# A change to a kernel

A Trainium2 kernel in raw Bass. Each change is traced through the code before it is run; then its result is given, and at the end why.

## The inputs

From the reference program:

~~~python
kernel_name = 'mk_lm_tower_d2_tok_ids1024_r4_724232'
~~~

The reference program's inputs, by name, type and shape:

~~~text
x: int32 [8, 256]
L0_tok_symbol_table: float32 [250, 256]
L0_tok_level_emb: float32 [4, 256]
L0_tok_prec_emb: float32 [7, 256]
L0_tok_scale_weights: float32 [5]
L0_tok_freq_adjust: float32 [128]
L0_tok_comb_weights: float32 [5]
L0_attn_w: float32 [256]
L0_attn_u: float32 [256]
L0_attn_mix_k: float32 [256]
L0_attn_mix_v: float32 [256]
L0_attn_mix_r: float32 [256]
L0_attn_Wk: float32 [256, 256]
L0_attn_Wv: float32 [256, 256]
L0_attn_Wr: float32 [256, 256]
L0_attn_Wo: float32 [256, 256]
L0_ffn_w1: float32 [1024, 256]
L0_ffn_conv_w: float32 [1024, 1, 3]
L0_ffn_conv_b: float32 [1024]
L0_ffn_w2: float32 [256, 1024]
L1_attn_w_attn: float32 [256, 768]
L1_attn_b_attn: float32 [768]
L1_attn_w_proj: float32 [256, 256]
L1_attn_b_proj: float32 [256]
L1_ffn_clip_x: float32 [1]
L1_ffn_clip_down: float32 [1]
L1_ffn_w_gate: float32 [704, 256]
L1_ffn_w_up: float32 [704, 256]
L1_ffn_w_down: float32 [256, 704]
~~~

## The kernel

This version passes the check below. Parts that the changes do not touch are left out, as marked.

~~~python
from contextlib import ExitStack
import numpy as np
import concourse.bass as bass
from concourse import mybir
F32, BF16, I32 = mybir.dt.float32, mybir.dt.bfloat16, mybir.dt.int32
ALU, ACT, AX = mybir.AluOpType, mybir.ActivationFunctionType, mybir.AxisListType
P = 128
B, S, D = 8, 256, 256
TT = S // P
DC = D // P
V = 250
HID, HC = 1024, 8
H, HD = 16, 16
SLOT = 32
QC = H * SLOT // P
FF, FC = 704, 6
CH = 4
NCAND = 8 * CH
ROWS = H * TT
FULL_NEWTON = 20
GROUPS = ((0, 10), (10, 16))
SUM_TOL = 2.0 ** -15
NEWTON = 4
MAGIC = 12582912.0
NEG = -1e30
EPS = 1e-5
ATTN_SCALE = 0.25
TWO_PI_HI, TWO_PI_MID, TWO_PI_LO = 6.28125, 0.0019350051879882812, 3.0199157663e-07
class Chain:
    def __init__(self, eng, sem):
        self.eng, self.sem, self.base, self.n, self.total = eng, sem, 0, 0, 0
    def enter(self, i, per, times):
        self.total += self.n
        self.base = self.total + i * per
        self.n, self.per, self.times = 0, per, times
    def at(self, base):
        self.base, self.n = base, 0
    def leave(self):
        assert self.n == self.per, (self.n, self.per)
        self.total += self.per * self.times
        self.base, self.n = self.total, 0
    def inc(self, ins):
        ins.then_inc(self.sem, 1)
        self.n += 1
    def sync(self):
        self.eng.wait_ge(self.sem, self.base + self.n)
    def step(self, ins):
        self.inc(ins)
        self.sync()
    def sync_apart(self, scratch):
        self.sync()
        self.inc(self.eng.memset(scratch, 0.0))
def tower(nc, d, out):
    ctx = ExitStack()
    with ctx:
        def sb(name, shape, dt=F32):
            return ctx.enter_context(nc.sbuf_tensor(name, shape, dt))
        def sem(name):
            return ctx.enter_context(nc.semaphore(name))
        bank = [ctx.enter_context(nc.psum_tensor(f"bank{i}", [P, 512], F32)) for i in range(8)]
        class Arena:
            def __init__(self, tensor):
                self.tensor, self.at = tensor, 0
            def take(self, shape, dt=F32):
                n = int(np.prod(shape))
                words = n if dt == F32 else n // 2
                ap = self.tensor[:, self.at:self.at + words]
                self.at += words
                assert self.at <= self.tensor.shape[1], self.at
                if dt != F32:
                    ap = ap.bitcast(dt)
                if len(shape) > 1:
                    names = " ".join(f"d{i}" for i in range(len(shape)))
                    ap = ap.rearrange(f"p ({names}) -> p {names}", **{f"d{i}": n for i, n in enumerate(shape)})
                return ap
            def back(self, at=0):
                self.at = at
        ident = sb("ident", [P, P])
        ident16 = sb("ident16", [P, P], BF16)
        mask = sb("mask", [P, P], BF16)
        iota = sb("iota", [P, 8])
        ones = sb("ones", [P, P])
        wait_scratch = sb("wait_scratch", [P, 16])
        neg_half = sb("neg_half", [P, TT])
        tok_room = sb("tok_room", [P, B * S])
        tok_bc = tok_room[:].bitcast(I32)
        small = sb("small", [P, 16])
        sym = sb("sym", [P, 2, D])
        lev = sb("lev", [4, D])
        prec = sb("prec", [7, D])
        prec_sel = sb("prec_sel", [7, V])
        tab = sb("tab", [P, 3, 3, D], BF16)
        freqs = sb("freqs", [P, 2, P])
        posn = sb("posn", [P, TT, D])
        tok8 = sb("tok8", [8, S], I32)
        oh_lv = sb("oh_lv", [4, B * S], BF16)
        cols = sb("cols", [P, 5, DC])
        wneg = sb("wneg", [P, DC])
        wkvr = sb("wkvr", [P, 4, DC, D])
        h = sb("h", [P, B * TT, D])
        h3 = sb("h3", [P, B * TT, D])
        xn4 = sb("xn4", [P, B * TT, D])
        work = sb("work", [P, 19872])
        room = Arena(work)
        stats = sb("stats", [P, TT, 6])
        mv = sb("mv", [P, TT, 2])
        veps = sb("veps", [P, TT])
        rstd = sb("rstd", [P, TT])
        xn = sb("xn", [P, TT, D])
        early = Arena(h3[:].rearrange("p a b -> p (a b)"))
        w1f = early.take([DC, HID])
        w2f = early.take([HC, D])
        early = Arena(xn4[:].rearrange("p a b -> p (a b)"))
        mask32 = early.take([P])
        wdf = sb("wdf", [P, DC, FC * P])
        TERNARY_AT = 12800
        room.back(TERNARY_AT)
        pe = room.take([5, TT, D])
        lv_row = room.take([B * S])[0:4, :]
        arg = early.take([TT, D])
        rnd = early.take([TT, D])
        early.back(P)
        taps = early.take([HC, 3, P])
        lv8 = h[0:8, 0:8, :]
        room.back()
        onehot = room.take([2, S], BF16)
        xT = room.take([DC, S + 1])
        xd = room.take([DC, S])
        xm = room.take([3, DC, S])
        o_s = room.take([DC, S + 1])
        p_s = room.take([DC, S + 1])
# ... lines 132 to 178 left out
        PT = room.take([4, 3 * P])
# ... lines 180 to 204 left out
        TB = 512
        xq4T = room.take([DC, TB], BF16)
        sg = room.take([3, TB])
        GATE_BANKS, UP_BANKS = (2, 3, 6), (4, 5, 7)
# ... lines 209 to 211 left out
        NTB = B * S // TB
# ... lines 213 to 324 left out
        LD_SMALL, LD_TOK, LD_MIX, LD_TERN, LD_ATT, LD_LATE = (16 * n for n in (6, 7, 2, 4, 9, 2))
# ... lines 326 to 372 left out
            def mixer_rsqrt(b):
                pool.wait_ge(a_var, b + 1)
                pool.tensor_tensor(rstd[:], veps[:], neg_half[:], ALU.pow).then_inc(a_rstd, 1)
            def ternary_rsqrt(b):
                pool.wait_ge(f_var, b + 1)
                pool.tensor_tensor(rstd_f[:], veps_f[:], neg_half[:], ALU.pow).then_inc(f_rstd, 1)
            def mixer_receptance(b):
                pool.wait_ge(a_xd, b + 1)
                pool.tensor_tensor(xm[:, 2], xd[:], cols[:, 4, :].unsqueeze(2).broadcast_to([P, DC, S]), ALU.mult)\
                    .then_inc(pool_chain, 1)
                pool.wait_ge(pool_chain, 2 * b + 1)
                pool.tensor_tensor(xm[:, 2], xm[:, 2], xT[:, :, 0:S], ALU.add).then_inc(a_mixr, 1)
            def mixer_denominator(b):
                pool.wait_ge(a_q, b + 1)
                pool.wait_ge(a_e[2], b + 1)
                pool.tensor_tensor(no[:], e3[:], q_s[:, :, 0:S], ALU.mult).then_inc(pool_chain, 1)
                pool.wait_ge(a_e[3], b + 1)
                pool.wait_ge(pool_chain, 2 * b + 2)
                pool.tensor_tensor(no[:], no[:], e4[:], ALU.add).then_inc(a_n, 1)
# ... lines 392 to 404 left out
            def attention(first):
                def rsqrt(n):
                    pool.wait_ge(g_var, n)
                    pool.tensor_tensor(rstd[:], veps[:], neg_half[:], ALU.pow).then_inc(g_rstd, 1)
                def residual(b, i):
                    pool.wait_ge(g_q, i + 1)
                    pool.tensor_tensor(h3[:, bass.ds(b * TT, TT), :], h[:, bass.ds(b * TT, TT), :],
                                       b_proj[:].unsqueeze(1).broadcast_to([P, TT, D]), ALU.add)\
                        .then_inc(g_pre, 1)
                def row_sums(i):
                    pool.wait_ge(g_ys, i * QC + QC)
                    pool.tensor_tensor(ysum, ysum, yT, ALU.add).then_inc(g_sum, 1)
                rsqrt(2 * first + 1)
                rsqrt(2 * first + 2)
                residual(0, first)
                with pool.Fori(0, B - 2) as b:
                    rsqrt(2 * b + (2 * first + 3))
                    residual(b + 1, b + (first + 1))
                    row_sums(b + first)
                    rsqrt(2 * b + (2 * first + 4))
                residual(B - 1, first + B - 1)
                row_sums(first + B - 2)
                rsqrt(2 * first + 2 * B - 1)
                row_sums(first + B - 1)
                rsqrt(2 * first + 2 * B)
# ... lines 430 to 439 left out
        def _(act):
# ... lines 441 to 449 left out
            def mixer_transposed(b):
                act.wait_ge(a_xT, b + 1)
                act.activation(xT[:, :, 1:S + 1], bank[1][:].rearrange("p (c s) -> p c s", c=DC),
                               ACT.Copy).then_inc(a_xTs, 1)
            def mixer_exponentials(b):
                for j, e in enumerate((e1, e2, e3, e4)):
                    act.wait_ge(a_t[j], b + 1)
                    act.activation(e[:], e[:], ACT.Exp).then_inc(a_e[j], 1)
                act.wait_ge(a_r, b + 1)
                act.activation(er[:], bank[3][:].rearrange("p (c s) -> p c s", c=DC), ACT.Exp,
                               scale=-1.0).then_inc(a_e[4], 1)
            def ternary_transposed(b):
                act.wait_ge(f_xqT, b + 1)
                act.activation(xqT[:], bank[7][:, 0:S].bitcast(BF16).rearrange("p (c s) -> p c s", c=DC),
                               ACT.Copy).then_inc(f_xqTs, 1)
                act.activation(dq_row[:], bank[7][:, S:2 * S], ACT.Copy).then_inc(f_dqr, 1)
            def silu(b):
                for m in range(HC):
                    if m % 2 == 0:
                        act.wait_ge(f_conv, b * 4 + (m // 2 + 1))
                    ins = act.activation(cv[:, m, :], bank[4 + m // 2][:, (m % 2) * S:(m % 2 + 1) * S], ACT.Silu,
                                         bias=conv[:, m, 3:4])
                ins.then_inc(f_silu, 1)
            def hidden_round(b):
                act.wait_ge(f_hs, b + 1)
                act.activation(cv[:], cv[:], ACT.Identity, bias=iota[:, 4:5]).then_inc(f_hr, 1)
# ... lines 476 to 495 left out
            def queries_keys(i):
                act.wait_ge(g_xT, i + 1)
                act.activation(xTg[:], bank[2][:].rearrange("p (c s) -> p c s", c=DC), ACT.Copy)\
                   .then_inc(g_xTs, 1)
                for first, ready, dst, scale, done in ((0, g_q, qT, ATTN_SCALE, g_qs), (2, g_k, kT_s, 1.0, g_ks)):
                    act.wait_ge(ready, i + 1)
                    for m in range(QC):
                        ins = act.activation(dst[:, m, :], bank[first + m // 2][:, (m % 2) * S:(m % 2 + 1) * S],
                                             ACT.Identity, bias=bqk[:, first // 2, m:m + 1], scale=scale)
                    ins.then_inc(done, 1)
            def scores(i, n):
                act.wait_ge(g_s, i * H + (n + 1))
                act.activation(z[:, n, :], bank[2 + n % 2][:, 0:3 * P], ACT.Copy).then_inc(g_z, 1)
            def weigh(i, n):
                act.wait_ge(g_tau, i * len(GROUPS) + (1 if n < GROUPS[0][1] else 2))
                if n >= 4:
                    act.wait_ge(g_pT, i * H + (n - 3))
                for t, lo, hi in ((0, 0, P), (1, P, 3 * P)):
                    ins = act.activation(weights[:, n % 4, lo:hi], z[:, n, lo:hi], ACT.Relu,
                                         bias=ntau[:, 2 * n + t:2 * n + t + 1])
                ins.then_inc(g_p, 1)
            def transposed(i, n):
                act.wait_ge(g_pT, i * H + (n + 1))
                act.activation(PT[:, n % 4, :], bank[n % 2][:, 0:3 * P], ACT.Copy).then_inc(g_pTs, 1)
            def outputs(i, m):
                if m == 0:
                    act.wait_ge(g_free, i + 1)
                    act.wait_ge(g_sum, i + 1)
                act.wait_ge(g_y, i * QC + (m + 1))
                act.activation(yT[:, m, :], bank[5 + m % 2][:, 0:S], ACT.Copy).then_inc(g_ys, 1)
# ... lines 526 to 540 left out
            def attention(first):
                if first == 0:
                    queries_keys(0)
                    silu(B - 1)
                    hidden_round(B - 1)
                else:
                    queries_keys(first)
                heads(first, None)
                with act.Fori(0, B - 1) as b:
                    queries_keys(b + (first + 1))
                    heads(b + (first + 1), b + first)
                heads(None, first + B - 1)
# ... lines 553 to 571 left out
        def _(pe_):
# ... lines 573 to 592 left out
            def mixer_transposes(b):
                pe_.wait_ge(a_xn, b + 1)
                for t in range(TT):
                    for c in range(DC):
                        mm = pe_.transpose(bank[1][:, c * S + t * P:c * S + (t + 1) * P],
                                           xn[:, t, c * P:(c + 1) * P], ident[:])
                mm.then_inc(a_xT, 1)
# ... lines 600 to 610 left out
            def mixer_output(b):
                pe_.wait_ge(a_rw, b + 1)
                for t in range(TT):
                    for c in range(DC):
                        mm = pe_.matmul(bank[0][:, t * D:(t + 1) * D], rw[:, c, t * P:(t + 1) * P],
                                        wkvr[:, 3, c, :], start=(c == 0), stop=(c == DC - 1))
                mm.then_inc(a_o, 1)
# ... lines 618 to 638 left out
            def convolution(b):
                for m in range(HC):
                    if m % 2 == 0:
                        pe_.wait_ge(f_deq, b * 4 + (m // 2 + 1))
                    for k in range(3):
                        mm = pe_.matmul(bank[4 + m // 2][:, (m % 2) * S:(m % 2 + 1) * S], taps[:, m, k, :],
                                        hidT[:, m, k:k + S], start=(k == 0), stop=(k == 2))
                    if m % 2:
                        mm.then_inc(f_conv, 1)
            def token_maxima(b):
                pe_.wait_ge(f_cmax, b + 1)
                for t in range(TT):
                    mm = pe_.transpose(bank[4][:, t * P:(t + 1) * P], cmax[:, t * P:(t + 1) * P], ident[:])
                mm.then_inc(f_cmaxT, 1)
            def token_scales(b):
                pe_.wait_ge(f_s2, b + 1)
                for t in range(TT):
                    mm = pe_.transpose(bank[5][:, t * P:(t + 1) * P],
                                       qscale[:, t:t + 1].broadcast_to([P, P]), ident[:])
                mm.then_inc(f_s2r, 1)
            def ternary_output(b):
                pe_.wait_ge(f_hq, b + 1)
                for t in range(TT):
                    for m in range(HC):
                        mm = pe_.matmul(bank[0][:, t * D:(t + 1) * D], hq[:, m, t * P:(t + 1) * P],
                                        w2q[:, m, :], start=(m == 0), stop=(m == HC - 1))
                mm.then_inc(f_o, 1)
            embedding(0)
            pe_.wait_ge(f_sum, 1)
            pe_.matmul(bank[7][:, 0:2], ones[:], wsum[:, 0:2], start=True, stop=True).then_inc(f_mean, 1)
            mixer_transposes(0)
            pe_.wait_ge(ld_mix, LD_MIX)
            mixer_projections(0)
            mixer_output(0)
            pe_.wait_ge(f_w, 1)
            pe_.wait_ge(f_taps, 1)
            embedding(1)
            ternary_transposes(0)
            mixer_transposes(1)
            def side_by_side(b, last):
                hidden(b)
                mixer_projections(b + 1)
                convolution(b)
                mixer_output(b + 1)
                token_maxima(b)
                token_scales(b)
                if not last:
                    embedding(b + 2)
                ternary_output(b)
                ternary_transposes(b + 1)
                if not last:
                    mixer_transposes(b + 2)
            with pe_.Fori(0, B - 2) as b:
                side_by_side(b, False)
            side_by_side(B - 2, True)
            hidden(B - 1)
            def queries_keys(i, behind):
                pe_.wait_ge(g_xn, i + 1)
                if behind:
                    pe_.wait_ge(g_z, i * H)
                for t in range(TT):
                    for c in range(DC):
                        mm = pe_.transpose(bank[2][:, c * S + t * P:c * S + (t + 1) * P],
                                           xn[:, t, c * P:(c + 1) * P], ident[:])
                mm.then_inc(g_xT, 1)
                pe_.wait_ge(g_xTs, i + 1)
                for j, done in ((0, g_q), (1, g_k)):
                    for m in range(QC):
                        for c in range(DC):
                            mm = pe_.matmul(bank[2 * j + m // 2][:, (m % 2) * S:(m % 2 + 1) * S],
                                            wqk[:, j, c, m * P:(m + 1) * P], xTg[:, c, :],
                                            start=(c == 0), stop=(c == DC - 1))
                    mm.then_inc(done, 1)
            def scores(i, n):
                if n == 0:
                    pe_.wait_ge(g_ks, i + 1)
                if n >= 2:
                    pe_.wait_ge(g_z, i * H + (n - 1))
                r, m, o = slice(SLOT * (n % 4), SLOT * (n % 4) + HD), n // 4, bank[2 + n % 2]
                pe_.matmul(o[:, 0:P], qT[r, m, 0:P], kT_s[r, m, 0:P], start=True, stop=False,
                           skip_group_check=True)
                pe_.matmul(o[:, P:3 * P], qT[r, m, P:2 * P], kT_s[r, m, :], start=False, stop=False,
                           skip_group_check=True)
                pe_.matmul(o[:, 0:P], ident16[:], mask[:], start=False, stop=False, skip_group_check=True)
                pe_.matmul(o[:, 2 * P:3 * P], ident16[:], mask[:], start=False, stop=True,
                           skip_group_check=True).then_inc(g_s, 1)
            def transposed(j, n):
                pe_.wait_ge(g_p, j * H + (n + 1))
                if n == 0:
                    pe_.wait_ge(g_qs, j + 1)
                for k in range(3):
                    mm = pe_.transpose(bank[n % 2][:, k * P:(k + 1) * P], weights[:, n % 4, k * P:(k + 1) * P],
                                       ident[:])
                mm.then_inc(g_pT, 1)
            def values(j, n):
                m = n // 4
                if n == 0:
                    pe_.wait_ge(g_vs, j + 1)
                if n % 4 == 0 and m >= 2:
                    pe_.wait_ge(g_ys, j * QC + (m - 1))
                pe_.wait_ge(g_pTs, j * H + (n + 1))
                o, pT = bank[5 + m % 2][SLOT * (n % 4):SLOT * (n % 4 + 1), 0:S], PT[:, n % 4, :]
                pe_.matmul(o, vA[:, 0, n * SLOT:(n + 1) * SLOT], pT[:, 0:2 * P], start=True, stop=False,
                           skip_group_check=True)
                mm = pe_.matmul(o[:, P:2 * P], vA[:, 1, n * SLOT:(n + 1) * SLOT], pT[:, 2 * P:3 * P],
                                start=False, stop=True, skip_group_check=True)
                if n % 4 == 3:
                    mm.then_inc(g_y, 1)
            def projection(j):
                pe_.wait_ge(g_ys, j * QC + QC)
                for t in range(TT):
                    for m in range(QC):
                        mm = pe_.matmul(bank[4][:, t * D:(t + 1) * D], yT[:, m, t * P:(t + 1) * P],
                                        wproj[:, m, :], start=(m == 0), stop=(m == QC - 1))
                mm.then_inc(g_o, 1)
            def new_values(i):
                for t in range(TT):
                    for c in range(DC):
                        mm = pe_.matmul(bank[7][:, t * D:(t + 1) * D], xTg[:, c, t * P:(t + 1) * P],
                                        wv[:, c, :], start=(c == 0), stop=(c == DC - 1))
                mm.then_inc(g_v, 1)
            TERNARY_OUTPUT = 7
            def attention(first):
                queries_keys(first, False)
                if first == 0:
                    convolution(B - 1)
                    token_maxima(B - 1)
                    token_scales(B - 1)
                new_values(first)
                for n in range(H):
                    scores(first, n)
                    if first == 0 and n == TERNARY_OUTPUT:
                        ternary_output(B - 1)
                if first == 0:
                    pe_.wait_ge(f_h, B)
                with pe_.Fori(0, B - 1) as b:
                    i, j = b + (first + 1), b + first
                    queries_keys(i, True)
                    pe_.wait_ge(g_vs, i)
                    new_values(i)
                    for n in range(H):
                        transposed(j, n)
                        scores(i, n)
                        if n >= 1:
                            values(j, n - 1)
                    values(j, H - 1)
                    projection(j)
                j = first + B - 1
                for n in range(H):
                    transposed(j, n)
                    if n >= 1:
                        values(j, n - 1)
                values(j, H - 1)
                projection(j)
            attention(0)
            pe_.wait_ge(w_q8, 1)
            for c in range(DC):
                for n in range(2 * FC):
                    pe_.transpose(bank[2 * c + n // 8][:].bitcast(BF16)[:, (n % 8) * P:(n % 8 + 1) * P],
                                  guq[:, n // FC, n % FC, c * P:(c + 1) * P], ident16[:])
                for n in range(FC):
                    at = (n % 4) * D + c * P
                    pe_.transpose(bank[5 + n // 4][:].bitcast(BF16)[:, at:at + P],
                                  wdq[:, c, n * P:(n + 1) * P], ident16[:])
                mm = pe_.transpose(bank[7][:, c * P:(c + 1) * P], ds[:, 0, c:c + 1].broadcast_to([P, P]),
                                   ident[:])
            mm.then_inc(w_q8T, 1)
            pe_.wait_ge(i_col, 1)
            pe_.transpose(bank[7][0:1, 0:P], glob[:, 3:4], ident[:]).then_inc(i_row, 1)
            pe_.wait_ge(g_flag, 1)
            redo = pe_.value_load(flag[0:1, 0:1], min_val=0, max_val=1)
            with pe_.If(redo > 0):
                attention(B)
            def turn(n):
                pe_.wait_ge(i_col, n + 1)
                pe_.transpose(bank[7][0:1, 0:P], glob[:, 3:4], ident[:]).then_inc(i_row, 1)
                pe_.wait_ge(i_max, n)
                pe_.matmul(bank[7][:, P:P + 1], ones[0:1, :], glob[0:1, 1:2], start=True, stop=True)\
                   .then_inc(i_all, 1)
            turn(1)
            def int8_transposes(tb):
                pe_.wait_ge(i_x, tb + 1)
                for t in range(4):
                    for c in range(DC):
                        mm = pe_.transpose(bank[c][:, t * P:(t + 1) * P], xr[:, t, c * P:(c + 1) * P],
                                           ident[:])
                mm.then_inc(i_xT, 1)
            def gate_up(tb, m):
                if m == 0:
                    pe_.wait_ge(i_xTs, tb + 1)
                if m >= 3:
                    pe_.wait_ge(i_gu, tb * FC + (m - 2))
                for k, (banks, done) in enumerate(((GATE_BANKS, i_g), (UP_BANKS, i_u))):
                    for c in range(DC):
                        mm = pe_.matmul(bank[banks[m % 3]][:],
                                        wguT[:, c, (k * FC + m) * P:(k * FC + m + 1) * P], xq4T[:, c, :],
                                        start=(c == 0), stop=(c == DC - 1))
                    mm.then_inc(done, 1)
            def gate_up_block(tb, last):
                gate_up(tb, 0)
                for m in range(1, FC):
                    if m == 2 and not last:
                        int8_transposes(tb + 1)
                    gate_up(tb, m)
            int8_transposes(0)
            with pe_.Fori(0, NTB - 1) as tb:
                gate_up_block(tb, False)
            gate_up_block(NTB - 1, True)
            turn(2)
            for tb in range(NTB):
                pe_.wait_ge(j_gq, tb + 1)
                for t in range(4):
                    for m in range(FC):
                        mm = pe_.matmul(bank[2 * tb + t // 2][:, (t % 2) * D:(t % 2 + 1) * D],
                                        gq[:, tb % 2, m, t * P:(t + 1) * P], wdT[:, m, :],
                                        start=(m == 0), stop=(m == FC - 1))
                mm.then_inc(j_o, 1)
        @block.vector
        def _(dve):
            c = Chain(dve, dve_chain)
            step, inc, sync = c.step, c.inc, c.sync
            waited = wait_scratch[:, 0:1]
            def mixer_tokens(b):
                tok = tok_bc[:, bass.ds(b * S, S)]
                inc(dve.tensor_scalar(onehot[:, 0, :], tok, iota[:, 0:1], None, ALU.is_equal))
                dve.tensor_scalar(onehot[:, 1, :], tok, iota[:, 1:2], None, ALU.is_equal).then_inc(a_onehot, 1)
            inc(dve.memset(ones[:], 1.0))
            inc(dve.memset(xT[:], 0.0))
            inc(dve.memset(p_s[:], 0.0))
            inc(dve.memset(q_s[:], 0.0))
            inc(dve.memset(o_s[:], NEG))
            inc(dve.memset(lv8[:, 7, :], 1.0))
# ... lines 871 to 964 left out
            def mixer_norm(b):
                dve.wait_ge(a_rstd, b + 1)
                for t in range(TT):
                    xn_ins = dve.tensor_scalar(xn[:, t, :], h[:, bass.ds(b * TT + t, 1), :], mv[:, t, 0:1],
                                               rstd[:, t:t + 1], ALU.subtract, ALU.mult)
                xn_ins.then_inc(a_xn, 1)
            def mixer_mix(b):
                dve.wait_ge(a_xTs, b + 1)
                dve.tensor_tensor(xd[:], xT[:, :, 1:S + 1], xT[:, :, 0:S], ALU.subtract).then_inc(a_xd, 1)
                dve.wait_ge(a_xd, b + 1)
                for j in (0, 1):
                    for m in range(DC):
                        mix = dve.scalar_tensor_tensor(xm[:, j, m, :], xd[:, m, :], cols[:, 2 + j, m:m + 1],
                                                       xT[:, m, 0:S], ALU.mult, ALU.add)
                mix.then_inc(a_mix, 1)
# ... lines 980 to 1012 left out
            def mixer_numerator(b):
                dve.wait_ge(a_q, b + 1)
                dve.wait_ge(a_e[2], b + 1)
                dve.wait_ge(a_e[3], b + 1)
                inc(dve.tensor_tensor(n1[:], e3[:], p_s[:, :, 0:S], ALU.mult))
                inc(dve.tensor_tensor(n2[:], e4[:], vT, ALU.mult))
                sync()
                inc(dve.tensor_tensor(n1[:], n1[:], n2[:], ALU.add))
            def mixer_gate(b):
                dve.wait_ge(a_n, b + 1)
                dve.wait_ge(a_e[4], b + 1)
                step(dve.scalar_tensor_tensor(no[:], er[:], 1.0, no[:], ALU.add, ALU.mult))
                step(dve.reciprocal(no[:], no[:]))
                dve.tensor_tensor(rw[:], n1[:], no[:], ALU.mult).then_inc(a_rw, 1)
            def mixer_residual(b):
                hb = h[:, bass.ds(b * TT, TT), :]
                dve.wait_ge(a_o, b + 1)
                inc(dve.tensor_tensor(hb, hb, bank[0][:].rearrange("p (t n) -> p t n", t=TT), ALU.add))
# ... lines 1031 to 1057 left out
            def hidden_scaled(b):
                dve.wait_ge(f_dqr, b + 1)
                for g in range(4):
                    dve.wait_ge(f_hid[g], b + 1)
                    deq = dve.tensor_tensor(hidT[:, 2 * g:2 * g + 2, 1:S + 1],
                                            bank[4 + g][:].rearrange("p (c s) -> p c s", c=2),
                                            dq_row[:].unsqueeze(1).broadcast_to([P, 2, S]), ALU.mult)
                    deq.then_inc(f_deq, 1)
            def hidden_maxima(b):
                dve.wait_ge(f_silu, b + 1)
                dve.tensor_reduce(cmax[:], cv[:].rearrange("p m s -> p s m"), AX.X, ALU.max,
                                  apply_absolute_value=True).then_inc(f_cmax, 1)
            def hidden_scales(b):
                dve.wait_ge(f_cmaxT, b + 1)
                step(dve.tensor_reduce(amax[:], bank[4][:, 0:S].rearrange("p (t s) -> p t s", t=TT), AX.X,
                                       ALU.max))
                step(dve.tensor_scalar(amax[:], amax[:], 1e-5, 1.0 / 127.0, ALU.max, ALU.mult))
                dve.reciprocal(qscale[:], amax[:]).then_inc(f_s2, 1)
                inc(dve.tensor_scalar(dq_h[:], amax[:], wsum[:, 3:4], None, ALU.mult))
            def hidden_rescale(b):
                dve.wait_ge(f_s2r, b + 1)
                dve.tensor_tensor(cv[:], cv[:], bank[5][:, 0:S].unsqueeze(1).broadcast_to([P, HC, S]),
                                  ALU.mult).then_inc(f_hs, 1)
            def hidden_quantise(b):
                dve.wait_ge(f_hr, b + 1)
                dve.tensor_scalar(hq[:], cv[:], MAGIC, 127.0, ALU.subtract, ALU.min).then_inc(f_hq, 1)
            def ternary_residual(b):
                dve.wait_ge(f_o, b + 1)
                for t in range(TT):
                    ht = h[:, bass.ds(b * TT + t, 1), :]
                    last = dve.scalar_tensor_tensor(ht, bank[0][:, t * D:(t + 1) * D], dq_h[:, t:t + 1], ht,
                                                    ALU.mult, ALU.add)
                last.then_inc(f_h, 1)
# ... lines 1091 to 1100 left out
            def ternary_weights(w, wq, j):
                step(dve.tensor_scalar(w[:], w[:], wsum[:, 4 + j:5 + j], MAGIC, ALU.mult, ALU.add))
                step(dve.tensor_scalar(w[:], w[:], MAGIC, 1.0, ALU.subtract, ALU.min))
                return dve.tensor_scalar(wq[:], w[:], -1.0, None, ALU.max)
# ... lines 1105 to 1107 left out
            mixer_numerator(0)
            mixer_gate(0)
            ternary_weights(w2f, w2q, 1).then_inc(f_w, 1)
            mixer_residual(0)
            ternary_stats(0)
            mixer_tokens(1)
            mixer_stats(1)
            ternary_quantise(0)
            mixer_norm(1)
            def side_by_side(b, last):
                mixer_mix(b + 1)
                hidden_scaled(b)
                mixer_exponents(b + 1)
                mixer_sums(b + 1)
                mixer_numerator(b + 1)
                if not last:
                    mixer_tokens(b + 2)
                mixer_gate(b + 1)
                hidden_maxima(b)
                hidden_scales(b)
                mixer_residual(b + 1)
                hidden_rescale(b)
                ternary_stats(b + 1)
                if not last:
                    mixer_stats(b + 2)
                hidden_quantise(b)
                ternary_quantise(b + 1)
                if not last:
                    mixer_norm(b + 2)
                ternary_residual(b)
            PER_AF = 37
            with dve.Fori(0, B - 2) as b:
                c.enter(b, PER_AF, B - 2)
                side_by_side(b, False)
                c.leave()
            side_by_side(B - 2, True)
            dve.wait_ge(ld_att, LD_ATT)
            inc(dve.tensor_scalar(bqk[:, 0, :], bqk[:, 0, :], ATTN_SCALE, None, ALU.mult))
            inc(dve.memset(vA, 0.0))
            sync()
            inc(dve.memset(vA.rearrange("p t (h n) -> p t h n", h=H)[:, :, :, HD], 1.0))
            inc(dve.tensor_copy(crow, inv_k[:, 0:1, :].broadcast_to([P, ROWS, 8])))
            inc(dve.tensor_copy(creset, inv_k[:, 1:2, :].broadcast_to([P, ROWS, 8])))
            inc(dve.memset(amax4[:], 0.0))
            dve.memset(wait_scratch[:, 10:11], 0.0).then_inc(g_free, 1)
            sync()
            flat = lambda ap: ap.rearrange("p a b -> p (a b)")
            def norm(c, src, dst, b, n, meanwhile=None):
                inc, sync = c.inc, c.sync
                for t in range(TT):
                    inc(dve.bn_stats(stats[:, t, :], src[:, bass.ds(b * TT + t, 1), :]))
                c.sync_apart(waited)
                for t in range(TT):
                    inc(dve.bn_aggr(mv[:, t, :], stats[:, t, :]))
                sync()
                dve.tensor_scalar(veps[:], mv[:, :, 1], EPS, None, ALU.add).then_inc(g_var, 1)
                if meanwhile:
                    meanwhile()
                dve.wait_ge(g_rstd, n)
                for t in range(TT):
                    ins = dve.tensor_scalar(dst(t), src[:, bass.ds(b * TT + t, 1), :], mv[:, t, 0:1],
                                            rstd[:, t:t + 1], ALU.subtract, ALU.mult)
                return ins
            PER_G = 11 + len(GROUPS) * (7 + 7 * NEWTON)
            newton = Chain(dve, newton_chain)
            STEPS_NEWTON = 13
            def full_rows(group, b):
                count = group[1] - group[0]
                with dve.Fori(0, FULL_NEWTON) as k:
                    with dve.Fori(0, count) as turn:
                        n = turn + group[0]
                        newton.at(((b * H + group[0]) * FULL_NEWTON + k * count + turn) * STEPS_NEWTON)
                        for t, lo, hi in ((0, 0, P), (1, P, 3 * P)):
                            zt = z[:, bass.ds(n, 1), lo:hi].rearrange("p a s -> p (a s)")
                            above, over_it = (flat(cdiff[:, v])[:, 0:hi - lo] for v in range(2))
                            tr = tau[:, bass.ds(2 * n + t, 1)]
                            newton.inc(dve.tensor_scalar(above, zt, tr, tr, ALU.max, ALU.subtract))
                            newton.step(dve.tensor_scalar(over_it, zt, tr, None, ALU.is_gt))
                            dve.tensor_reduce(tstep[:, 0, t:t + 1], above, AX.X, ALU.add)
                            newton.step(dve.tensor_reduce(tstep[:, 1, t:t + 1], over_it, AX.X, ALU.add))
                            newton.step(dve.reciprocal(tstep[:, 2, t:t + 1], tstep[:, 1, t:t + 1]))
                            newton.step(dve.scalar_tensor_tensor(tstep[:, 0, t:t + 1], tstep[:, 0, t:t + 1], 1.0,
                                                                 tstep[:, 2, t:t + 1], ALU.subtract, ALU.mult))
                            newton.step(dve.tensor_tensor(tr, tr, tstep[:, 0, t:t + 1], ALU.add))
                        newton.inc(dve.memset(waited, 0.0))
                        assert newton.n == STEPS_NEWTON
            def candidates(i, hd):
                if hd % 2 == 0:
                    dve.wait_ge(g_z, i * H + (hd + 2))
                    dve.memset(wait_scratch[:, hd // 2 + 1:hd // 2 + 2], 0.0)
                for part in range(TT * CH):
                    mx = candidates_of_part(hd, part)
                return mx
            def candidates_of_part(hd, part):
                t, j = part // CH, part % CH
                row = (z[:, hd, 0:P], z[:, hd, P:3 * P])[t]
                return dve.max(cand[:, TT * hd + t, 8 * j:8 * j + 8],
                               row.rearrange("p (k c) -> p c k", c=CH)[:, j, :])
            NEWTON_WAITS = 6
            BESIDE = (GROUPS[1][1] - GROUPS[1][0]) * TT * CH // (NEWTON * NEWTON_WAITS)
            def candidates_beside(i, k):
                for n in range(k * BESIDE, (k + 1) * BESIDE):
                    hd, part = GROUPS[1][0] + n // (TT * CH), n % (TT * CH)
                    if hd % 2 == 0 and part == 0:
                        dve.wait_ge(g_z, i * H + (hd + 2))
                        dve.memset(wait_scratch[:, hd // 2 + 1:hd // 2 + 2], 0.0)
                    mx = candidates_of_part(hd, part)
                return mx
            def residual_beside(c, b, i, n, k):
                hb = h3[:, bass.ds(b * TT, TT), :]
                if k == 7:
                    dve.wait_ge(g_pre, i + 1)
                    dve.wait_ge(g_o, i + 1)
                    c.inc(dve.tensor_tensor(hb, hb, bank[4][:].rearrange("p (t n) -> p t n", t=TT), ALU.add))
                elif k == 8:
                    dve.memset(wait_scratch[:, 10:11], 0.0).then_inc(g_free, 1)
                    for t in range(TT):
                        c.inc(dve.bn_stats(stats[:, t, :], h3[:, bass.ds(b * TT + t, 1), :]))
                elif k == 10:
                    for t in range(TT):
                        c.inc(dve.bn_aggr(mv[:, t, :], stats[:, t, :]))
                elif k == 12:
                    dve.tensor_scalar(veps[:], mv[:, :, 1], EPS, None, ALU.add).then_inc(g_var, 1)
                elif k == 16:
                    dve.wait_ge(g_rstd, n)
                    for t in range(TT):
                        ins = dve.tensor_scalar(xn4[:, bass.ds(b * TT + t, 1), :],
                                                h3[:, bass.ds(b * TT + t, 1), :], mv[:, t, 0:1],
                                                rstd[:, t:t + 1], ALU.subtract, ALU.mult)
                    c.inc(ins)
                elif k == 18:
                    dve.tensor_reduce(amax4[:, bass.ds(b, 1)], xn4[:, bass.ds(b * TT, TT), :], AX.XY,
                                      ALU.max, apply_absolute_value=True).then_inc(g_h, 1)
            def group_tau(c, group, b, i, general, rest=None):
                inc, sync = c.inc, c.sync
                beside = group == GROUPS[0] and not general
                count = [0]
                def step(ins):
                    inc(ins)
                    sync()
                def newton_step(ins):
                    inc(ins)
                    if beside:
                        mx = candidates_beside(i, count[0])
                        if count[0] == NEWTON * NEWTON_WAITS - 1:
                            inc(mx)
                    elif rest:
                        rest(count[0])
                    count[0] += 1
                    sync()
                rows = slice(TT * group[0], TT * group[1])
                cd, cs, tr = cand[:, rows], csum[:, rows], tau[:, rows]
                diff, ts = cdiff[:, :, rows], tstep[:, :, rows]
                parts = cd.rearrange("p r (c k) -> p r k c", c=CH)
                inc(dve.tensor_reduce(cs, parts, AX.X, ALU.add))
                inc(dve.tensor_reduce(ts[:, 0, :], parts[:, :, 0, :], AX.X, ALU.max))
                sync()
                step(dve.tensor_tensor_scan(flat(cs), flat(creset[:, rows]), flat(cs), 0.0, ALU.mult, ALU.add))
                step(dve.scalar_tensor_tensor(cs, cs, 1.0, crow[:, rows], ALU.subtract, ALU.mult))
                step(dve.tensor_reduce(tr, cs, AX.X, ALU.max))
                step(dve.scalar_tensor_tensor(tr, ts[:, 0, :], 1.0, tr, ALU.subtract, ALU.max))
                for _ in range(NEWTON):
                    newton_step(dve.tensor_tensor(diff[:, 0], cd, tr.unsqueeze(2).broadcast_to(list(cd.shape)),
                                                  ALU.subtract))
                    inc(dve.tensor_scalar(diff[:, 1], diff[:, 0], 0.0, None, ALU.is_gt))
                    newton_step(dve.tensor_scalar(diff[:, 0], diff[:, 0], 0.0, None, ALU.max))
                    newton_step(dve.tensor_reduce(ts[:, 0:2, :], diff, AX.X, ALU.add))
                    newton_step(dve.reciprocal(ts[:, 2, :], ts[:, 1, :]))
                    newton_step(dve.scalar_tensor_tensor(ts[:, 0, :], ts[:, 0, :], 1.0, ts[:, 2, :],
                                                         ALU.subtract, ALU.mult))
                    newton_step(dve.tensor_tensor(tr, tr, ts[:, 0, :], ALU.add))
                if general:
                    c.sync_apart(waited)
                    full_rows(group, b)
                dve.tensor_scalar(ntau[:, rows], tr, -1.0, None, ALU.mult).then_inc(g_tau, 1)
            def keep_values(i, behind):
                dve.wait_ge(g_v, i + 1)
                if behind:
                    dve.wait_ge(g_y, i * QC)
                for t in range(TT):
                    ins = dve.tensor_tensor(vA[:, t, :].rearrange("p (h n) -> p h n", h=H)[:, :, 0:HD],
                                            bank[7][:, t * D:(t + 1) * D].rearrange("p (h n) -> p h n", h=H),
                                            v_bias[:].rearrange("p (h n) -> p h n", h=H), ALU.add)
                ins.then_inc(g_vs, 1)
            def thresholds(c, b, i, n, behind, general, rest=None):
                step, inc, sync = c.step, c.inc, c.sync
                at = 0
                if n is not None:
                    at = 2
                    dve.wait_ge(g_xT, i + 1)
                    norm(c, h, lambda t: xn[:, t, :], b + 1, n,
                         lambda: [candidates(i, hd) for hd in range(at)]).then_inc(g_xn, 1)
                for group in GROUPS:
                    if group == GROUPS[0] or general:
                        for hd in range(max(group[0], at), group[1]):
                            mx = candidates(i, hd)
                        inc(mx)
                    if group[1] == H:
                        keep_values(i, behind)
                    sync()
                    group_tau(c, group, b, i, general, rest if group == GROUPS[1] and not general else None)
            def residual(c, b, i, n):
                dve.wait_ge(g_pre, i + 1)
                dve.wait_ge(g_o, i + 1)
                hb = h3[:, bass.ds(b * TT, TT), :]
                c.inc(dve.tensor_tensor(hb, hb, bank[4][:].rearrange("p (t n) -> p t n", t=TT), ALU.add))
                c.sync()
                dve.memset(wait_scratch[:, 10:11], 0.0).then_inc(g_free, 1)
                c.sync_apart(waited)
                c.inc(norm(c, h3, lambda t: xn4[:, bass.ds(b * TT + t, 1), :], b, n))
                c.sync()
                dve.tensor_reduce(amax4[:, bass.ds(b, 1)], xn4[:, bass.ds(b * TT, TT), :], AX.XY, ALU.max,
                                  apply_absolute_value=True).then_inc(g_h, 1)
            def int8_weights():
                dve.wait_ge(ld_late, LD_LATE)
                for k in range(2):
                    inc(dve.tensor_reduce(gus[:, k], wguf[k], AX.X, ALU.max, apply_absolute_value=True))
                step(dve.tensor_reduce(ds[:, 0, :], wdf[:], AX.X, ALU.max, apply_absolute_value=True))
                for scale, inverse in ((gus[:], guinv[:]), (ds[:, 0, :], ds[:, 1, :])):
                    step(dve.tensor_scalar(scale, scale, 1e-30, 1.0 / 127.0, ALU.max, ALU.mult))
                    step(dve.reciprocal(inverse, scale))
                for k in range(2):
                    for n in range(FC):
                        inc(dve.tensor_scalar(wguf[k][:, n, :], wguf[k][:, n, :], guinv[:, k, n:n + 1],
                                              MAGIC, ALU.mult, ALU.add))
                for m in range(DC):
                    inc(dve.tensor_scalar(wdf[:, m, :], wdf[:, m, :], ds[:, 1, m:m + 1], MAGIC,
                                          ALU.mult, ALU.add))
                sync()
                for k in range(2):
                    dve.tensor_scalar(guq[:, k], wguf[k], MAGIC, 127.0, ALU.subtract, ALU.min)
                dve.tensor_scalar(wdq, wdf[:], MAGIC, 127.0, ALU.subtract, ALU.min).then_inc(w_q8, 1)
            TERNARY_RESIDUAL = 7
            def attention(c, first, general):
                norm(c, h, lambda t: xn[:, t, :], 0, 2 * first + 1).then_inc(g_xn, 1)
                if general:
                    thresholds(c, 0, first, 2 * first + 2, False, True)
                else:
                    hidden_scaled(B - 1)
                    dve.wait_ge(g_xT, 1)
                    norm(c, h, lambda t: xn[:, t, :], 1, 2).then_inc(g_xn, 1)
                    hidden_maxima(B - 1)
                    hidden_scales(B - 1)
                    hidden_rescale(B - 1)
                    hidden_quantise(B - 1)
                    first_group, last_group = GROUPS
                    for hd in range(*first_group):
                        mx = candidates(0, hd)
                        if hd == TERNARY_RESIDUAL:
                            ternary_residual(B - 1)
                    inc(mx)
                    sync()
                    group_tau(c, first_group, 0, 0, False)
                    keep_values(0, False)
                    sync()
                    group_tau(c, last_group, 0, 0, False)
                    inc(dve.memset(ysum, 0.0))
                    sync()
                    dve.memset(wait_scratch[:, 11:12], 0.0).then_inc(g_sum, 1)
                turns = B - 2
                with dve.Fori(0, turns) as b:
                    c.enter(b, PER_G + (len(GROUPS) + 2 if general else 0), turns)
                    n_rest = 2 * b + (2 * first + 4)
                    thresholds(c, b + 1, b + (first + 1), 2 * b + (2 * first + 3), True, general,
                               lambda k: residual_beside(c, b, b + first, n_rest, k))
                    if general:
                        residual(c, b, b + first, n_rest)
                    c.leave()
                thresholds(c, B - 1, first + B - 1, None, True, general)
                residual(c, B - 2, first + B - 2, 2 * first + 2 * B - 1)
                if not general:
                    int8_weights()
                residual(c, B - 1, first + B - 1, 2 * first + 2 * B)
            attention(c, 0, False)
            dve.wait_ge(w_q8T, 1)
            for m in range(DC):
                inc(dve.tensor_copy(wguT[:, m, 0:8 * P], bank[2 * m][:].bitcast(BF16)))
                inc(dve.tensor_copy(wguT[:, m, 8 * P:12 * P], bank[2 * m + 1][:, 0:2 * P].bitcast(BF16)))
            inc(dve.tensor_copy(wdT[:, 0:4, :].rearrange("p a b -> p (a b)"), bank[5][:].bitcast(BF16)))
            inc(dve.tensor_copy(wdT[:, 4:6, :].rearrange("p a b -> p (a b)"), bank[6][:, 0:D].bitcast(BF16)))
            inc(dve.tensor_copy(ds_row[:], bank[7][:, 0:D]))
            sync()
            dve.wait_ge(g_sum, B + 1)
            step(dve.tensor_reduce(glob[:, 0:1], ysum, AX.XY, ALU.max))
            dve.tensor_tensor(glob[:, 3:4], glob[:, 0:1], iota[:, 2:3], ALU.mult).then_inc(i_col, 1)
            dve.wait_ge(i_row, 1)
            step(dve.tensor_reduce(glob[0:1, 1:2], bank[7][0:1, 0:P], AX.X, ALU.max))
            dve.tensor_scalar(flag[:], glob[0:1, 1:2], B + SUM_TOL, None, ALU.is_gt).then_inc(g_flag, 1)
            dve.wait_ge(g_flag, 1)
            redo = dve.value_load(flag[0:1, 0:1], min_val=0, max_val=1)
            again = Chain(dve, again_chain)
            with dve.If(redo > 0):
                attention(again, B, True)
            dve.wait_ge(clip_exp, 1)
            dve.wait_ge(g_h, B)
            step(dve.tensor_scalar(clips[:], clips[:], 1.0, None, ALU.add))
            step(dve.reciprocal(clips[:], clips[:]))
            step(dve.tensor_scalar(clips[:], clips[:], 1.0 / 127.0, None, ALU.mult))
            def everywhere(n, src):
                step(dve.tensor_reduce(glob[:, 0:1], src, AX.X, ALU.max))
                dve.tensor_copy(glob[:, 3:4], glob[:, 0:1]).then_inc(i_col, 1)
                dve.wait_ge(i_row, n + 1)
                dve.tensor_reduce(glob[0:1, 1:2], bank[7][0:1, 0:P], AX.X, ALU.max).then_inc(i_max, 1)
                dve.wait_ge(i_all, n)
                step(dve.tensor_copy(glob[:, 2:3], bank[7][:, P:P + 1]))
            everywhere(1, amax4[:, 0:B])
            step(dve.tensor_tensor(glob[:, 4:5], glob[:, 2:3], clips[:, 0:1], ALU.mult))
            step(dve.reciprocal(glob[:, 5:6], glob[:, 4:5]))
            step(dve.tensor_scalar(gusx[:], gus[:], glob[:, 4:5], None, ALU.mult))
            def int8_activations(c, tb):
                c.step(dve.tensor_scalar(xr, xn4[:, bass.ds(tb * 4, 4), :], glob[:, 5:6], 127.0, ALU.mult, ALU.min))
                dve.tensor_scalar(xr, xr, -128.0, MAGIC, ALU.max, ALU.add).then_inc(i_x, 1)
            def keep_transposed(tb):
                dve.wait_ge(i_xT, tb + 1)
                for m in range(DC):
                    ins = dve.tensor_scalar(xq4T[:, m, :], bank[m][:], MAGIC, None, ALU.subtract)
                ins.then_inc(i_xTs, 1)
            def gate(tb):
                for m in range(FC):
                    dve.wait_ge(i_u, tb * FC + (m + 1))
                    dve.wait_ge(i_sg, tb * FC + (m + 1))
                    dve.scalar_tensor_tensor(gated[:, m, bass.ds(tb * TB, TB)], bank[UP_BANKS[m % 3]][:],
                                             gusx[:, 1, m:m + 1], sg[:, m % 3, :], ALU.mult, ALU.mult)\
                       .then_inc(i_gu, 1)
            def gated_maximum(c, tb):
                dve.wait_ge(i_gu, tb * FC + FC)
                c.inc(dve.tensor_reduce(amax4[:, bass.ds(tb, 1)], gated[:, :, bass.ds(tb * TB, TB)], AX.XY,
                                        ALU.max, apply_absolute_value=True))
            int8_activations(c, 0)
            keep_transposed(0)
            int8_activations(c, 1)
            PER_I = 2
            with dve.Fori(0, NTB - 2) as tb:
                c.enter(tb, PER_I, NTB - 2)
                gate(tb)
                keep_transposed(tb + 1)
                gated_maximum(c, tb)
                int8_activations(c, tb + 2)
                c.leave()
            gate(NTB - 2)
            keep_transposed(NTB - 1)
            gated_maximum(c, NTB - 2)
            gate(NTB - 1)
# ... lines 1451 to 1477 left out
def _chunks(a, n=P):
    return np.ascontiguousarray(a.reshape(-1, n, a.shape[-1]).transpose(1, 0, 2))
# ... lines 1480 to 1507 left out
def _padded(a, axis, n=SLOT):
    a = np.moveaxis(a, axis, -1)
    out = np.zeros(a.shape[:-1] + (H, n), a.dtype)
    out[..., :HD] = a.reshape(a.shape[:-1] + (H, HD))
    return np.moveaxis(out.reshape(a.shape[:-1] + (H * n,)), -1, axis)
# ... lines 1513 to 1540 left out
def kernel(**inputs):
# ... lines 1542 to 1546 left out
    for name, a in {**_layout(host), **_constants()}.items():
        a = np.ascontiguousarray(a)
        arrays[f"in_{name}"] = a
        d[name] = nc.dram_tensor(f"in_{name}", a.shape, mybir.dt.from_np(a.dtype), kind="ExternalInput").ap()
    out = nc.dram_tensor("out_0", (B, S, D), F32, kind="ExternalOutput").ap()
# ... lines 1552 to 1555 left out
~~~

## The check

Each version is built for the chip and then run in the instruction-level simulator with its race detector on. The run must end, and the outputs must be finite and agree with the reference within bounds. A version can fail by a data race, a semaphore race, a deadlock, NaN or inf, wrong values, a read of memory that it has not written, or a refusal by the build. The simulator fills memory that was never written with NaN and refuses most reads of bytes that still belong to an earlier tile.

## Change 1, to the kernel above

~~~diff
--- before.py
+++ after.py
@@ -757,7 +757,7 @@
                         mm = pe_.matmul(bank[7][:, t * D:(t + 1) * D], xTg[:, c, t * P:(t + 1) * P],
                                         wv[:, c, :], start=(c == 0), stop=(c == DC - 1))
                 mm.then_inc(g_v, 1)
-            TERNARY_OUTPUT = 7
+            TERNARY_OUTPUT = 2
             def attention(first):
                 queries_keys(first, False)
                 if first == 0:
@@ -1215,27 +1215,27 @@
                 return mx
             def residual_beside(c, b, i, n, k):
                 hb = h3[:, bass.ds(b * TT, TT), :]
-                if k == 7:
+                if k == 3:
                     dve.wait_ge(g_pre, i + 1)
                     dve.wait_ge(g_o, i + 1)
                     c.inc(dve.tensor_tensor(hb, hb, bank[4][:].rearrange("p (t n) -> p t n", t=TT), ALU.add))
-                elif k == 8:
+                elif k == 4:
                     dve.memset(wait_scratch[:, 10:11], 0.0).then_inc(g_free, 1)
                     for t in range(TT):
                         c.inc(dve.bn_stats(stats[:, t, :], h3[:, bass.ds(b * TT + t, 1), :]))
-                elif k == 10:
+                elif k == 6:
                     for t in range(TT):
                         c.inc(dve.bn_aggr(mv[:, t, :], stats[:, t, :]))
-                elif k == 12:
+                elif k == 8:
                     dve.tensor_scalar(veps[:], mv[:, :, 1], EPS, None, ALU.add).then_inc(g_var, 1)
-                elif k == 16:
+                elif k == 13:
                     dve.wait_ge(g_rstd, n)
                     for t in range(TT):
                         ins = dve.tensor_scalar(xn4[:, bass.ds(b * TT + t, 1), :],
                                                 h3[:, bass.ds(b * TT + t, 1), :], mv[:, t, 0:1],
                                                 rstd[:, t:t + 1], ALU.subtract, ALU.mult)
                     c.inc(ins)
-                elif k == 18:
+                elif k == 15:
                     dve.tensor_reduce(amax4[:, bass.ds(b, 1)], xn4[:, bass.ds(b * TT, TT), :], AX.XY,
                                       ALU.max, apply_absolute_value=True).then_inc(g_h, 1)
             def group_tau(c, group, b, i, general, rest=None):
@@ -1337,7 +1337,7 @@
                 for k in range(2):
                     dve.tensor_scalar(guq[:, k], wguf[k], MAGIC, 127.0, ALU.subtract, ALU.min)
                 dve.tensor_scalar(wdq, wdf[:], MAGIC, 127.0, ALU.subtract, ALU.min).then_inc(w_q8, 1)
-            TERNARY_RESIDUAL = 7
+            TERNARY_RESIDUAL = 3
             def attention(c, first, general):
                 norm(c, h, lambda t: xn[:, t, :], 0, 2 * first + 1).then_inc(g_xn, 1)
                 if general:
~~~

### Trace

1. Hunks in order.
 - Hunk 1: `TERNARY_OUTPUT` 7 → 2. PE issues `ternary_output(B - 1)` (bank 0, `hq`, `w2q`, `f_hq`, `f_o`) after `scores(0, 2)`.
 - Hunk 2: `residual_beside` indices k 7, 8, 10, 12, 16, 18 → 3, 4, 6, 8, 13, 15. It touches `h3`, bank 4, `stats`, `mv`, `veps`, `rstd`, `xn4`, `amax4`, and `g_pre`, `g_o`, `g_free`, `g_var`, `g_rstd`, `g_h`.
 - Hunk 3: `TERNARY_RESIDUAL` 7 → 3. DVE issues `ternary_residual(B - 1)` (bank 0, `dq_h`, `h`, `f_o`, `f_h`) after the candidates of head 3.

2. Can the new PE position block? `ternary_output(7)` waits `f_hq` ≥ 8. That comes from `hidden_quantise(B - 1)` on DVE, issued before the first `candidates(0, hd)`, so it needs no `g_z`. It waits `f_hr`, which ACT gives in `hidden_round(B - 1)`, before `heads(first, None)`. The chain behind it (`f_silu`, `f_cmaxT`, `f_s2r`) rests on `convolution`, `token_maxima` and `token_scales`, all issued on PE before `new_values(0)`. No link goes through a score after head 2, so the wait is met.

3. Can hunk 3 close a cycle with hunk 1? DVE reaches head 2 and waits `g_z` ≥ 0 + 2 + 2 = 4, which needs `scores(0, 3)`. PE issues that after `ternary_output`, whose `f_hq` DVE has already given. `scores(0, 3)` waits `g_z` ≥ 2, from ACT copies of heads 0 and 1. ACT's score copies are in the left-out `heads`, but `scores(i, n)` waits only on `g_s`. Then DVE handles head 3 and waits `f_o` ≥ 8, from PE work issued before `scores(0, 3)`. Every arrow points backwards; there is no cycle.

4. Is bank 0 free at the earlier point? Its prior content is the query projection: `bank[2 * j + m // 2]` with j = 0 gives banks 0 and 1. ACT copies those into `qT`, then copies the keys and increments `g_ks`. `scores(0, 0)` waits `g_ks` ≥ 1, and PE is past that wait before `ternary_output`. The Trainium skill's page on PSUM says ScalarE is strict FIFO, so the key copy's completion covers the query copies. DVE reads bank 0 only after `f_o`.

5. Who writes bank 0 next? Scores 3 to 15 use `bank[2 + n % 2]`, banks 2 and 3. `transposed(j, 0)` writes bank 0, and the line before the loop, `pe_.wait_ge(f_h, B)`, still stands. With B = 8 that wait needs the last `ternary_residual`. So no TensorE write meets the DVE read.

6. Is `dq_h` safe to read earlier on DVE? It is written in `hidden_scales`, before `hidden_rescale`, whose `f_hs` goes through ACT to `f_hr`, which `hidden_quantise` waits for. VectorE runs in order, so the wait on `f_hr` covers `dq_h`; `f_o` adds another round trip. This does not depend on heads 4 to 7.

7. Does the earlier write of `h` batch 7 hit a reader? Before it, DVE normalises batches 0 and 1, and Pool's `residual(0, first)` reads batch 0. Batch 7 is read in later turns by `norm` and Pool's `residual(B - 1, ...)`; the latter waits `g_q` ≥ 8, from PE work after `f_h`. The order holds. The arena placement of `hq` is left out; moving its last read earlier cannot put it after a later writer.

8. For hunk 2, `newton_step` does `inc(ins)`, then `rest(count[0])`, then `sync()`. NEWTON = 4 with six steps gives k = 0..23, and all six new indices occur. An instruction counted by `c.inc` inside `rest` is therefore complete before the DVE issues the work of k + 1.

9. Running the chain:
 - k = 3: add into `h3`, counted, synced.
 - k = 4: `bn_stats` reads `h3`, counted, synced.
 - k = 6: `bn_aggr` reads `stats`, one further sync at k = 5 between.
 - k = 8: `veps` from `mv`, synced at k = 6; raises `g_var`.
 - k = 13: waits `g_rstd` ≥ n, writes `xn4`, counted, synced.
 - k = 15: reduces `xn4`, raises `g_h`.
 Each read follows its producer's sync.

10. Is the chain total changed? The counted instructions are 1 + 2 + 2 + 1 = 6 as before. `PER_G` = 11 + 2 · (7 + 28) = 81. Outside `rest`, norm gives 2 + 1 + 2 = 5; group 0 candidates 1; each `group_tau` 2 + 4 + 4 · 7 = 34, so 68; plus `inc(mx)` beside 1. That is 5 + 1 + 68 + 1 + 6 = 81, so `leave()` agrees.

11. Can the earlier wait on `g_o` at k = 3 hang? In turn b the current batch is i = b + 1 and the residual's is j = b. `keep_values(i, True)` has already waited `g_y` ≥ i·QC, so PE has finished all values of j. `projection(j)` needs `g_ys`, from ACT `outputs(j, m)`, whose `g_free` ≥ j + 1 is met: 1 initially, plus one per earlier residual. For b = 0 it is 1; for b = 3 it is 4; for b = 5 it is 6. Its `g_sum` is Pool's, plus the DVE's first increment. Between k = 3 and k = 7 DVE raised nothing for another engine, so an earlier wait withholds nothing.

12. Can `g_free` fire while bank 4 is still being read? The memset at k = 4 follows the sync of k = 3, which includes the add. PE's next `projection` follows `g_ys` of the next batch, and ACT's `outputs` at m = 0 waits `g_free`. Bank 4 is clean.

13. Do `veps`, `rstd`, `mv` and `stats` clash with the turn's own `norm`? That norm waited `g_rstd` ≥ 2b + 3 before writing `xn`, so Pool has finished with `veps`. Its reads of `mv` and `rstd` precede many DVE syncs. Pool's order is `rsqrt(2b+3)`, `residual`, `row_sums(b)`, `rsqrt(2b+4)`; the `g_ys` that `row_sums` needs is already implied by `g_o` at k = 3. So `g_rstd` at k = 13 arrives. The next turn's `veps` write follows that wait.

14. The steps beside k = 13 and 15 use `diff`, `ts` and `tr`, which the residual does not touch. The `general` path and the last two residuals use `residual`, not `residual_beside`, and are unaltered.

15. Weighing: no fault was found. The riskiest new access is the earlier write and read of bank 0, closed by `g_ks` before it and `pe_.wait_ge(f_h, B)` after it; the next is the compressed residual chain, closed by the sync after every `rest`. Forecast: the version should pass, with the left-out `heads` as the remaining doubt.

Verdict before the run: it passes the check (chance of passing: 94 in 100).

### Result

The version passed the check.

## Why change 1 passed

A near version deadlocked:

~~~text
DeadlockException: Deadlock detected!
simulate(): machine quiescent with 15 timeline(s) still parked — deadlock:
  The program has branches, so an instruction said to be still to come may never run.
  Core 0: PE is stuck at I-1802 (RegisterMove, just after kernel.py:723): f_h (Sem172) is 7 and must be >= 8. Everything found on this core that adds to 
~~~

From that version to this one:

~~~diff
--- before.py
+++ after.py
@@ -19,5 +19,5 @@
 ROWS = H * TT
 FULL_NEWTON = 20
-GROUPS = ((0, 7), (7, 16))
+GROUPS = ((0, 10), (10, 16))
 SUM_TOL = 2.0 ** -15
 NEWTON = 4
@@ -758,5 +758,5 @@
                                         wv[:, c, :], start=(c == 0), stop=(c == DC - 1))
                 mm.then_inc(g_v, 1)
-            TERNARY_OUTPUT = 7
+            TERNARY_OUTPUT = 2
             def attention(first):
                 queries_keys(first, False)
@@ -1216,18 +1216,18 @@
             def residual_beside(c, b, i, n, k):
                 hb = h3[:, bass.ds(b * TT, TT), :]
-                if k == 7:
+                if k == 3:
                     dve.wait_ge(g_pre, i + 1)
                     dve.wait_ge(g_o, i + 1)
                     c.inc(dve.tensor_tensor(hb, hb, bank[4][:].rearrange("p (t n) -> p t n", t=TT), ALU.add))
-                elif k == 8:
+                elif k == 4:
                     dve.memset(wait_scratch[:, 10:11], 0.0).then_inc(g_free, 1)
                     for t in range(TT):
                         c.inc(dve.bn_stats(stats[:, t, :], h3[:, bass.ds(b * TT + t, 1), :]))
-                elif k == 10:
+                elif k == 6:
                     for t in range(TT):
                         c.inc(dve.bn_aggr(mv[:, t, :], stats[:, t, :]))
-                elif k == 12:
+                elif k == 8:
                     dve.tensor_scalar(veps[:], mv[:, :, 1], EPS, None, ALU.add).then_inc(g_var, 1)
-                elif k == 16:
+                elif k == 13:
                     dve.wait_ge(g_rstd, n)
                     for t in range(TT):
@@ -1236,5 +1236,5 @@
                                                 rstd[:, t:t + 1], ALU.subtract, ALU.mult)
                     c.inc(ins)
-                elif k == 18:
+                elif k == 15:
                     dve.tensor_reduce(amax4[:, bass.ds(b, 1)], xn4[:, bass.ds(b * TT, TT), :], AX.XY,
                                       ALU.max, apply_absolute_value=True).then_inc(g_h, 1)
@@ -1338,5 +1338,5 @@
                     dve.tensor_scalar(guq[:, k], wguf[k], MAGIC, 127.0, ALU.subtract, ALU.min)
                 dve.tensor_scalar(wdq, wdf[:], MAGIC, 127.0, ALU.subtract, ALU.min).then_inc(w_q8, 1)
-            TERNARY_RESIDUAL = 7
+            TERNARY_RESIDUAL = 3
             def attention(c, first, general):
                 norm(c, h, lambda t: xn[:, t, :], 0, 2 * first + 1).then_inc(g_xn, 1)
~~~

The fragile place is the last `ternary_residual(B - 1)`. It is issued only inside `for hd in range(*first_group):` under `if hd == TERNARY_RESIDUAL:`, so the constant must be a head of the first group. Here `GROUPS[0]` is (0, 10) and 3 is one of heads 0 to 9. The call runs once, its `last.then_inc(f_h, 1)` brings `f_h` from 7 to 8, and `pe_.wait_ge(f_h, B)` opens. The kernel before the change was safe in the same way, since 7 < 10.

The near version paired `GROUPS = ((0, 7), (7, 16))` with `TERNARY_RESIDUAL = 7`. `range(0, 7)` ends at 6, so the call was never issued. The message says it: PE stuck with `f_h` at 7, needing 8. The deciding rule comes from the code; the message confirms it.

The new positions also agree with each other. PE issues `ternary_output(B - 1)` after `scores(0, 2)`, and DVE waits for `f_o` after head 3. The heads 2 and 3 candidates wait `g_z` ≥ 4, which needs `scores(0, 3)`, issued after an output whose `f_hq` DVE gave before any candidates. The moved k values all lie in 0 to 23, with a `sync()` after each.

The trace in hindsight. The forecast was right. Steps 3 and 5 decided it: the head 3 ordering, and `pe_.wait_ge(f_h, B)` still being met. Step 5 names the wrong next writer of bank 0: inside the loop `queries_keys(i, True)` writes banks 0 and 1 before `transposed(j, 0)` does. Its conclusion holds, because that call also comes after `pe_.wait_ge(f_h, B)`. Recounted: `PER_G` is 11 + 2 · 35 = 81, and the increments are 5 + 1 + 68 + 1 + 6 = 81.

Step 3 says "Then DVE handles head 3" without testing that 3 lies in `range(0, 10)`, the one condition the near version broke; it is true here, but only assumed. Steps 3 and 7 lean on the left-out `heads` and the unseen placement of `hq`. The pass settles both doubts for the simulator; a chip run is not run.

To carry over. When a loop issues a one-off call at an index held in a constant, check that the index lies in the loop's range, and count the call's increments against the wait that needs them, whenever the constant or the range changes.
